# Four transformer layers with attention, feed-forward and mixture-of-experts blocks on 2048 tokens

A Trainium2 kernel in raw Bass, and a series of changes to it. Each change is traced through the code, then its result is given.

The kernel keeps the residual of 2048 tokens in `g.X` as 16 tiles of 128 tokens and runs twelve stages over it, an attention block between two feed-forward blocks in each of four layers. Each stage takes its buffers from the SBUF arena `AR` from offset 0 and uses eight PSUM banks, whose reuse is ordered by the tokens in `g.free`. Instructions are collected in one queue per engine; each bumps that engine's semaphore by 1 on completion, each DMA bumps its own by 16, and a token is a semaphore with a count to wait for. `barrier` makes every queue wait for the latest counts of the four compute engines after each stage. In `attn8` the scores of four heads at a time are built from three-way bf16 splits held in `SK`, and row maxima are computed some steps ahead of the exponentials; in `moe` eight experts are gated by `L2` and added into `g.X`.

## The inputs

The reference program's inputs, by name, type and shape:

~~~text
L0_attn_x: float32 [1, 2048, 128]
L0_attn_w_qkv: float32 [128, 384]
L0_attn_w_out: float32 [128, 128]
L0_attn_pos_bias: float32 [44, 16]
L0_attn_scale_embed: float32 [44, 8]
L0_attn_if_gain: float32 [16]
L0_ffn_w_gate: float32 [352, 128]
L0_ffn_w_up: float32 [352, 128]
L0_ffn_w_down: float32 [128, 352]
L1_attn_wq: float32 [128, 128]
L1_attn_bq: float32 [128]
L1_attn_wk: float32 [128, 128]
L1_attn_bk: float32 [128]
L1_attn_wv: float32 [128, 128]
L1_attn_bv: float32 [128]
L1_attn_wo: float32 [128, 128]
L1_attn_bo: float32 [128]
L1_ffn_wqkv: float32 [2, 128, 1536]
L1_ffn_q_scale: float32 [2, 64]
L1_ffn_k_scale: float32 [2, 64]
L1_ffn_wo: float32 [2, 512, 128]
L1_ffn_ln_g: float32 [2, 128]
L1_ffn_ln_b: float32 [2, 128]
L1_ffn_w1: float32 [2, 128, 682]
L1_ffn_b1: float32 [2, 682]
L1_ffn_w2: float32 [2, 341, 128]
L1_ffn_b2: float32 [2, 128]
L2_attn_Wq: float32 [128, 128]
L2_attn_bq: float32 [128]
L2_attn_Wk: float32 [128, 128]
L2_attn_bk: float32 [128]
L2_attn_Wv: float32 [128, 128]
L2_attn_bv: float32 [128]
L2_attn_Wo: float32 [128, 128]
L2_attn_bo: float32 [128]
L2_ffn_w_router: float32 [8, 128]
L2_ffn_w1: float32 [128, 2048]
L2_ffn_w2: float32 [2048, 128]
L3_attn_Wq: float32 [128, 128]
L3_attn_bq: float32 [128]
L3_attn_Wk: float32 [128, 128]
L3_attn_bk: float32 [128]
L3_attn_Wv: float32 [128, 128]
L3_attn_bv: float32 [128]
L3_attn_Wp: float32 [128, 128]
L3_attn_bp: float32 [128]
L3_attn_rel_bias_table: float32 [32, 16]
L3_ffn_Wr: float32 [128, 8]
L3_ffn_br: float32 [8]
L3_ffn_W1: float32 [8, 128, 512]
L3_ffn_b1: float32 [8, 512]
L3_ffn_W2: float32 [8, 512, 128]
L3_ffn_b2: float32 [8, 128]
~~~

## The kernel

This version passes the check below. Parts that the changes do not touch are left out, as marked.

~~~python
from contextlib import ExitStack
import numpy as np
import concourse.bass as bass
from concourse import mybir
ALU = mybir.AluOpType
ACT = mybir.ActivationFunctionType
AXX = mybir.AxisListType.X
F32 = mybir.dt.float32
BF16 = mybir.dt.bfloat16
I32 = mybir.dt.int32
N = 2048
NT = 16
OFFS = list(range(41)) + [128, 48, 192]
NJ = len(OFFS)
PAD = 192
NEG = -1.0e30
MAGIC = 1.5 * 2.0 ** 22
SPLIT = 2.0 ** 22 + 1.0
NSTAGE = 12
START = 0
def const_arrays():
    f = np.float32
    c = {}
    ident = np.eye(128, dtype=f)
    shift = np.zeros((128, 128), f)
    shift[np.arange(127), np.arange(1, 128)] = 1
    carry = np.zeros((128, 128), f)
    carry[127, 0] = 1
    blk = (np.arange(128)[:, None] // 8 == np.arange(16)[None, :]).astype(f)
    blk8 = (np.arange(128)[:, None] // 8 == np.arange(128)[None, :] // 8).astype(f)
    c["c_mats"] = np.concatenate([ident, ident[::-1], shift, carry, blk, blk8], axis=1)
    sel = np.zeros((2, 3, 16, 2, 128), f)
    for k in range(2):
        for h in range(16):
            sel[k, :, h, k, 8 * h:8 * h + 8] = 1
    c["c_sel"] = sel.reshape(96, 256)
    t = np.arange(128)[:, None, None] + 128 * np.arange(2)[None, :, None]
    c["c_lmask"] = np.where(t < np.array(OFFS)[None, None, :], f(NEG), f(0)).astype(f).reshape(128, 2 * NJ)
    p = np.arange(128)[:, None]
    k = np.arange(192)[None, :] - 64
    d = p - k
    band = np.where((d >= 0) & (d <= 64), f(0), f(NEG)).astype(f)
    first = np.where(k < 0, f(NEG), band).astype(f)
    c["c_band"] = np.concatenate([band, first], axis=1)
    half = np.arange(0, 64, 2, dtype=f)
    inv = (f(1) / np.power(f(10000), half / f(64))).astype(f)
    fr = np.arange(N, dtype=f)[:, None] * inv[None, :]
    base = (half + f(0.4 * 64)) / f(1.4 * 64)
    power = (np.arange(N, dtype=f) - f(N // 2)) / f(32)
    sc = np.power(base[None, :], power[:, None]).astype(f)
    co, si = np.cos(fr), np.sin(fr)
    rt = np.stack([np.concatenate([co * sc, co * sc], 1), np.concatenate([-si * sc, si * sc], 1),
                   np.concatenate([co / sc, co / sc], 1), np.concatenate([-si / sc, si / sc], 1)], 1)
    c["c_rot"] = np.ascontiguousarray(rt.astype(f).reshape(NT, 128, 256).transpose(1, 0, 2)).reshape(128, NT * 256)
    idx = (f(np.pi / 2) * np.arange(1, N + 1, dtype=f) / f(N)).astype(f)
    scs = np.stack([np.sin(idx), np.cos(idx)], 1).astype(f)
    c["c_sc"] = np.ascontiguousarray(scs.reshape(NT, 128, 2).transpose(1, 0, 2)).reshape(128, 32)
    lt = (np.arange(8)[None, :] < np.arange(8)[:, None]).astype(f).reshape(1, 64)
    eye = np.eye(8, dtype=f).reshape(1, 64)
    c["c_lt"] = np.repeat(np.concatenate([lt, eye], 1), 128, 0)
    ang = np.arange(N, dtype=f)[None, :] * (f(1) / np.power(f(10000), np.arange(0, 8, 2, dtype=f) / f(8))).astype(f)[:, None]
    co, si = np.cos(ang).astype(f), np.sin(ang).astype(f)
    c["c_rot8"] = np.tile(np.stack([np.concatenate([co, co]), np.concatenate([-si, si])], 1), (16, 1, 1)).astype(f)
    n = np.arange(0, 256)
    big = 16 + (np.log(np.maximum(n, 1).astype(f) / f(16)) / f(np.log(8.0)) * f(16)).astype(np.int32)
    bucket = np.where(n < 16, n, np.minimum(big, 31))
    hot = np.zeros((32, 2, 384), f)
    neg = np.zeros((16, 2, 384), f)
    for y in range(383):
        for v, dl in ((0, 255 - y), (1, y - 127)):
            if dl >= 0:
                hot[bucket[dl], v, y] += 1
                hot[31, v, y] -= 1
            else:
                neg[:, v, y] = NEG
    c["c_hot"] = hot.reshape(32, 768)
    c["c_neg"] = neg.reshape(16, 768)
    return c
class Queue:
    def __init__(self, sem):
        self.sem, self.count, self.items, self.waited = sem, 0, [], {}
    def wait(self, *tokens):
        for t in tokens:
            if not t:
                continue
            if isinstance(t, list):
                self.wait(*t)
            elif self.waited.get(t[0].num, 0) < t[1]:
                self.waited[t[0].num] = t[1]
                self.items.append(lambda e, t=t: e.wait_ge(t[0], t[1]))
    def do(self, fn, *tokens):
        self.wait(*tokens)
        self.count += 1
        self.items.append(lambda e: fn(e).then_inc(self.sem, 1))
        return (self.sem, self.count)
    def now(self):
        return (self.sem, self.count) if self.count else None
    def tt(self, o, a, b, op, *w):
        return self.do(lambda e: e.tensor_tensor(o, a, b, op), *w)
    def ts(self, o, a, s1, s2, op0, op1, *w):
        if op1 is None:
            return self.do(lambda e: e.tensor_scalar(o, a, s1, None, op0), *w)
        return self.do(lambda e: e.tensor_scalar(o, a, s1, s2, op0, op1), *w)
    def stt(self, o, a, s, b, op0, op1, *w):
        return self.do(lambda e: e.scalar_tensor_tensor(o, a, s, b, op0, op1), *w)
    def red(self, o, a, op, *w, neg=None, mag=None):
        return self.do(lambda e: e.tensor_reduce(o, a, AXX, op, negate=neg, apply_absolute_value=mag), *w)
    def copy(self, o, a, *w):
        return self.do(lambda e: e.tensor_copy(o, a), *w)
    def act(self, o, a, f, *w, bias=0.0, scale=1.0, acc=None):
        return self.do(lambda e: e.activation(o, a, f, bias=bias, scale=scale, accum_out=acc), *w)
    def fill(self, o, v, *w):
        return self.do(lambda e: e.memset(o, v), *w)
    def recip(self, o, a, *w):
        return self.do(lambda e: e.reciprocal(o, a), *w)
    def mm(self, parts, *w):
        def fn(e):
            for o, l, r, a, z in parts:
                last = e.matmul(o, l, r, start=a, stop=z, skip_group_check=True)
            return last
        return self.do(fn, *w)
    def tr(self, parts, ident, *w):
        def fn(e):
            for o, a in parts:
                k = a.shape[0]
                last = e.transpose(o, a, ident[0:k, 0:k])
            return last
        return self.do(fn, *w)
class DmaSem:
    def __init__(self, sem):
        self.sem, self.count = sem, 0
    def load(self, q, o, a, *w):
        q.wait(*w)
        self.count += 16
        q.items.append(lambda e: e.dma_start(o, a).then_inc(self.sem, 16))
        return (self.sem, self.count)
class Arena:
    def __init__(self, t, size):
        self.t, self.size, self.at = t, size, 0
    def f32(self, *shape, parts=128):
        n = int(np.prod(shape))
        a = self.t[0:parts, self.at:self.at + n]
        self.at += n + (n & 1)
        assert self.at <= self.size, ("arena", self.at, self.size)
        return shaped(a, shape)
    def bf16(self, *shape, parts=128):
        n = int(np.prod(shape))
        m = (n + 1) // 2
        a = self.t[0:parts, self.at:self.at + m].bitcast(BF16)
        self.at += m + (m & 1)
        assert self.at <= self.size, ("arena", self.at, self.size)
        return shaped(a[:, 0:n], shape)
def shaped(a, shape):
    if len(shape) == 1:
        return a
    names = "abcd"[:len(shape)]
    return a.rearrange("p (%s) -> p %s" % (" ".join(names), " ".join(names)),
                       **{x: s for x, s in zip(names[1:], shape[1:])})
def bc(a, shape, *at):
    for x in at:
        a = a.unsqueeze(x)
    return a.broadcast_to(list(shape))
class Prog:
    pass
def build(nc, I, out, scr, stop=NSTAGE):
    ctx = ExitStack()
    with ctx:
        def sb(name, n):
            return ctx.enter_context(nc.sbuf_tensor(name, [128, n], F32))
        def sem(name):
            return ctx.enter_context(nc.semaphore(name))
        g = Prog()
        g.I, g.scr = I, scr
        g.X = shaped(sb("X", 2048)[:, :], (NT, 128))
        g.XN = shaped(sb("XN", 2048)[:, :], (NT, 128))
        g.XT = sb("XT", 2052)
        g.C = sb("C", 128 * 4 + 16 + 128)
        g.identb = ctx.enter_context(nc.sbuf_tensor("identb", [128, 128], BF16))
        g.st = shaped(sb("st", 96)[:, :], (NT, 6))
        g.mv = shaped(sb("mv", 32)[:, :], (NT, 2))
        g.rs = sb("rs", 16)
        g.half = sb("halves", 16)
        g.wr = Arena(sb("WR", 4200), 4200)
        g.ar = Arena(sb("AR", 41500), 41500)
        ps = ctx.enter_context(nc.psum_tensor("ps", [128, 4096], F32))
        g.ps = ps
        g.bank = [ps[:, 512 * b:512 * b + 512] for b in range(8)]
        g.free = [None] * 8
        V, A, G, P, S = (Queue(sem(n)) for n in ("s_dve", "s_act", "s_pool", "s_pe", "s_sp"))
        g.V, g.A, g.G, g.P, g.S = V, A, G, P, S
        g.l0_ready = False
        g.d_x, g.d_c, g.d_w, g.d_out, g.d_scr, g.d_w2 = (
            DmaSem(sem(n)) for n in ("d_x", "d_c", "d_w", "d_out", "d_scr", "d_w2"))
        g.d_st = [DmaSem(sem("d_st%d" % i)) for i in range(2)]
        g.d_ms = [DmaSem(sem("d_ms%d" % i)) for i in range(4)]
        g.d_ps = [DmaSem(sem("d_ps%d" % i)) for i in range(2)]
        g.d_h, g.d_r, g.d_b = (DmaSem(sem(n)) for n in ("d_h", "d_r", "d_b"))
        g.t_x = g.d_x.load(S, g.X, I["L0_attn_x"])
        g.t_c = g.d_c.load(S, g.C[:, :], I["c_mats"])
        g.ident, g.anti, g.shift, g.carry = (g.C[:, 128 * i:128 * i + 128] for i in range(4))
        g.blk = g.C[:, 512:528]
        g.blk8 = g.C[:, 528:656]
        g.t_half = V.fill(g.half[:, :], -0.5)
        V.copy(g.identb[:, :], g.ident, g.t_c)
        barrier(g)
        stages = [l0_ffn, l0_attn, l0_ffn, l1_ffn, l1_attn, l1_ffn,
                  l2_ffn, l2_attn, l2_ffn, l3_ffn, l3_attn, l3_ffn]
        for n in range(START, stop):
            g.ar.at = 0
            g.stage = n
            stages[n](g)
            barrier(g)
        t = g.d_out.load(S, out, g.X, g.V.now(), g.A.now(), g.G.now())
        S.wait(t, *[(d.sem, d.count) for d in [g.d_scr] + g.d_ps])
        block = ctx.enter_context(nc.Block())
        @block.vector
        def _(e):
            for f in V.items:
                f(e)
        @block.scalar
        def _(e):
            for f in A.items:
                f(e)
        @block.gpsimd
        def _(e):
            for f in G.items:
                f(e)
        @block.tensor
        def _(e):
            for f in P.items:
                f(e)
        @block.sync
        def _(e):
            for f in S.items:
                f(e)
        assert max(q.count for q in (V, A, G, P, S)) < 60000
def barrier(g):
    tokens = [q.now() for q in (g.V, g.A, g.G, g.P)]
    for q in (g.V, g.A, g.G, g.P, g.S):
        q.wait(*tokens)
    g.free = [None] * 8
def normalize(g, src, dst, *w):
    V, G = g.V, g.G
    ts = [V.do(lambda e, i=i: e.bn_stats(g.st[:, i, :], src[:, i, :]), *w) for i in range(NT)]
    for i in range(NT):
        t = V.do(lambda e, i=i: e.bn_aggr(g.mv[:, i, :], g.st[:, i, :]), ts[i])
    t = V.ts(g.rs[:, :], g.mv[:, :, 1], 1e-5, None, ALU.add, None, t)
    t = G.tt(g.rs[:, :], g.rs[:, :], g.half[:, :], ALU.pow, t, g.t_half)
    return [V.ts(dst[:, i, :], src[:, i, :], g.mv[:, i, 0:1], g.rs[:, i:i + 1], ALU.subtract, ALU.mult, t)
            for i in range(NT)]
def turn(g, src, dst, ready, scale=None, bias=None, shifted=False, banks=(0, 1)):
    A, V, P = g.A, g.V, g.P
    out = []
    for c in range(4):
        b = banks[c % len(banks)]
        t = P.tr([(g.bank[b][:, 128 * k:128 * k + 128], src[:, 4 * c + k, :]) for k in range(4)],
                 g.ident, g.free[b], ready[4 * c:4 * c + 4])
        cols = slice(512 * c, 512 * c + 512)
        if shifted:
            a = A.act(dst[0:64, cols], g.bank[b][0:64, :], ACT.Copy, t)
            v = V.copy(dst[64:128, 512 * c + 1:512 * c + 513], g.bank[b][64:128, :], t)
            g.free[b] = [a, v]
            out.append([a, v])
        elif scale is not None:
            g.free[b] = A.act(dst[:, cols], g.bank[b], ACT.Identity, t, scale=scale, bias=bias)
            out.append(g.free[b])
        else:
            g.free[b] = A.act(dst[:, cols], g.bank[b], ACT.Copy, t)
            out.append(g.free[b])
    return out
def quant(g, dst, src, ng, m, *w):
    V, G = g.V, g.G
    a, b, c, s, r = m
    sh = [128, ng, 16]
    ai = c.bitcast(I32)
    t = V.red(s, src, ALU.max, *w, mag=True)
    t1 = V.ts(r, s, (1.0 / 6.0) * (1.0 + 2.0 ** -22), 1e-12, ALU.mult, ALU.max, t)
    ts = V.ts(s, s, 1.0 / 6.0, 1e-12, ALU.mult, ALU.max, t)
    t = V.recip(r, r, t1)
    t = V.tt(a, src, bc(r, sh, 2), ALU.mult, t)
    t2 = V.stt(b, a, SPLIT, a, ALU.mult, ALU.subtract, t)
    t3 = g.A.act(c, a, ACT.Abs, t)
    t3 = V.ts(ai, c, 1.0, None, ALU.is_lt, None, t3)
    t2 = V.stt(b, a, SPLIT, b, ALU.mult, ALU.subtract, t2)
    t4 = V.ts(a, a, MAGIC, -MAGIC, ALU.add, ALU.add, t2, t3)
    t = V.do(lambda e: e.copy_predicated(b, ai, a), t4)
    return V.tt(dst, b, bc(s, sh, 2), ALU.mult, t, ts)
def l0_ffn(g):
    V, A, G, P, S = g.V, g.A, g.G, g.P, g.S
    ar = g.ar
    if not g.l0_ready:
# ... lines 292 to 295 left out
        W = ar.f32(1120)
# ... lines 297 to 316 left out
    H = ar.f32(2, 4, 352)
    SG = ar.f32(2, 352)
    HT = ar.f32(2, 3, 512)
# ... lines 320 to 369 left out
def l0_attn(g):
    V, A, G, P, S = g.V, g.A, g.G, g.P, g.S
    ar = g.ar
    I = g.I
    W = ar.f32(512)
# ... lines 375 to 381 left out
    QT = ar.f32(2048)
    KT = ar.f32(PAD + 2048)
    VT = ar.f32(PAD + 2048)
    NPR, LS, LT = 12, 4, 8
    PR = ar.f32(7, 512)
    PV = ar.f32(8, 512)
    PR = [PR[:, i, :] for i in range(7)] + [g.XN[:, 4 * i:4 * i + 4, :].rearrange("p a b -> p (a b)") for i in range(4)]
    PV = [PV[:, i, :] for i in range(8)] + [g.XT[:, 512 * i:512 * i + 512] for i in range(4)]
    S8 = ar.f32(6, 512)
    SM = ar.f32(4, NJ, 16)
    mx = ar.f32(4, 16)
    sm = ar.f32(4, 16)
    EP = ar.bf16(4, NJ, 3, 16)
    ET = ar.bf16(2, NJ // 2, 512, parts=96)
    YT = ar.f32(512)
# ... lines 397 to 430 left out
        def product(j):
            s = f["npr"] % 11
            f["npr"] += 1
            q = G if s % 4 == 3 else V
            o = PAD + 512 * c - OFFS[j]
            made[j] = s, q.tt(PR[s], QT[:, 512 * c:512 * c + 512], KT[:, o:o + 512], ALU.mult,
                              tq[:c + 1], tk, prf[s])
# ... lines 438 to 473 left out
        def expo(k):
            t = V.tt(SM[:, k, :, :], SM[:, k, :, :], bc(mx[:, k, :], [128, NJ, 16], 1), ALU.subtract, tkn[k])
            tkn[k] = A.act(SM[:, k, :, :], SM[:, k, :, :], ACT.Exp, t)
        def norm(k):
            t = V.red(sm[:, k, :], SM[:, k, :, :].rearrange("p j h -> p h j"), ALU.add, tkn[k])
            t = V.recip(sm[:, k, :], sm[:, k, :], t)
            t = V.tt(sm[:, k, :], sm[:, k, :], gain, ALU.mult, t)
            t = V.tt(SM[:, k, :, :], SM[:, k, :, :], bc(sm[:, k, :], [128, NJ, 16], 1), ALU.mult, t)
            tkn[k] = A.act(EP[:, k, :, 0, :], SM[:, k, :, :], ACT.Copy, t, f["ep"])
        def split(k):
            t = G.tt(SM[:, k, :, :], SM[:, k, :, :], EP[:, k, :, 0, :], ALU.subtract, tkn[k])
            t1 = A.act(EP[:, k, :, 1, :], SM[:, k, :, :], ACT.Copy, t)
            tkn[k] = G.tt(EP[:, k, :, 2, :], SM[:, k, :, :], EP[:, k, :, 1, :], ALU.subtract, t, t1)
# ... lines 487 to 521 left out
        def through(j):
            s = j % NPR
            pvf[s - 1] = P.mm([(g.bank[7], W[:, 384:512], PV[s - 1], j == 1, j == NJ - 1)], pair[j],
                              g.free[7] if j == 1 else None)
        def close():
            t = A.act(YT, g.bank[7], ACT.Copy, pvf[(NJ - 1) % NPR - 1], f["yt"])
            g.free[7] = t
            f["yt"] = P.tr([(g.bank[4][:, 128 * k:128 * k + 128], YT[:, 128 * k:128 * k + 128]) for k in range(4)],
                           g.ident, t, g.free[4])
            xs = g.X[:, 4 * c:4 * c + 4, :].rearrange("p a b -> p (a b)")
            g.free[4] = V.tt(xs, g.bank[4], xs, ALU.add, f["yt"])
# ... lines 533 to 543 left out
def weave(*lists):
    order = sorted((a + (b - a) * (i + 0.5) / len(x), k, i) for k, (x, a, b) in enumerate(lists) for i in range(len(x)))
    for _, k, i in order:
        lists[k][0][i]()
def l1_ffn(g):
    V, A, G, P, S = g.V, g.A, g.G, g.P, g.S
    ar = g.ar
    I = g.I
# ... lines 552 to 559 left out
    XF = g.XN
    tx = tn
    for l in range(2):
        ar.at = mark
        g.wr.at = 0
        WQ = g.wr.f32(1536)
        WO = g.wr.f32(4, 128)
# ... lines 567 to 569 left out
        LG = g.wr.f32(2)
        B2 = g.wr.f32(128)
        QS = g.wr.f32(4, 64)
# ... lines 573 to 581 left out
        KTA = ar.f32(4, 64 + 2048)
        rq = ar.f32(NT, 256)
        QK = ar.f32(3, 1024)
        T2 = ar.f32(1024)
        SQ = ar.f32(1024)
        QT = ar.f32(3, 4, 128)
        VS = ar.f32(7, 512)
        VP = ar.f32(8, 512, parts=64)
# ... lines 590 to 592 left out
        PB = ar.f32(3, 8, 192)
        PT = ar.f32(2, 8, 128)
        PTP = ar.f32(2, 8, 128, parts=64)
        OT = ar.f32(2, 4, 128)
# ... lines 597 to 601 left out
        def bank():
            b = 4 + nbk[0] % 4
            nbk[0] += 1
            return b
# ... lines 606 to 620 left out
        def proj_q(i):
            proj(i, 0)
        def proj_k(i):
            proj(i, 1)
        def proj_v(i):
            proj(i, 2)
# ... lines 627 to 651 left out
        def turn_q(i):
            b = bank()
            t = P.tr([(g.bank[b][:, 128 * k:128 * k + 128], QK[:, i % 3, 128 * k:128 * k + 128]) for k in range(4)],
                     g.ident, g.free[b], qkr[i])
            qkfree[i % 3] = t
            g.free[b] = tqt[i] = A.act(QT[:, i % 3, :, :].rearrange("p a b -> p (a b)"), g.bank[b], ACT.Copy, t,
                                       qtfree[i % 3])
        def turn_k(i):
            b = bank()
            t = P.tr([(g.bank[b][:, 128 * k:128 * k + 128], QK[:, i % 3, 512 + 128 * k:640 + 128 * k]) for k in range(4)],
                     g.ident, g.free[b], qkr[i])
            qkfree[i % 3] = t
            g.free[b] = tkt[i] = A.act(KTA[:, :, 64 + 128 * i:192 + 128 * i],
                                       g.bank[b].rearrange("p (a b) -> p a b", a=4), ACT.Copy, t)
        def place():
            return {h: g.bank[2 * (h % 2) + h // 4][:, 192 * (h // 2 % 2):192 * (h // 2 % 2) + 192] for h in range(8)}
# ... lines 668 to 691 left out
        def exps0(i):
            exps(i, (0, 1, 2))
        def exps1(i):
            exps(i, (3, 4, 5))
        def exps2(i):
            exps(i, (6, 7))
        def divide(i):
            t = V.recip(rs[:, i % 3, :], rs[:, i % 3, :], te[i])
            tp[i] = V.tt(PB[:, i % 3, :, :], PB[:, i % 3, :, :], bc(rs[:, i % 3, :], [128, 8, 192], 2), ALU.mult, t)
# ... lines 701 to 714 left out
        def turn_weights0(i):
            turn_weights(i, 0)
        def turn_weights1(i):
            turn_weights(i, 1)
# ... lines 719 to 750 left out
        GS = ar.f32(2, 512)
        HT = ar.f32(3, 2048)
# ... lines 753 to 771 left out
        for c in range(4):
# ... lines 773 to 787 left out
            for k in range(4):
                i = 4 * c + k
                for m in range(3):
                    r = min(128, 341 - 128 * m)
                    parts.append((g.bank[6 + c % 2][:, 128 * k:128 * k + 128], HT[0:r, m, 128 * i:128 * i + 128],
                                  W2[0:r, m, :], m == 0, m == 2))
            t = P.mm(parts, th[c], g.free[6 + c % 2])
            xs = XF[:, 4 * c:4 * c + 4, :].rearrange("p a b -> p (a b)")
            g.free[6 + c % 2] = V.tt(xs, g.bank[6 + c % 2], xs, ALU.add, t, tb2)
        barrier(g)
        tx = [None] * 16
    V.stt(g.X, XF, 0.5, g.X, ALU.mult, ALU.add)
def attn8(g, pre, names, scale, causal):
    V, A, G, P, S = g.V, g.A, g.G, g.P, g.S
    ar = g.ar
    I = g.I
    W = ar.f32(6 if causal else 4, 128)
    bqk = ar.f32(4 if causal else 2)
    bvb = ar.f32(2, 128)
    for k in range(len(names)):
        g.d_w.load(S, W[:, k, :], I[pre + names[k]])
    g.d_w.load(S, bqk, I[pre + "bqk"])
    tw = g.d_w.load(S, bvb, I[pre + "bvo"])
    SK = ar.bf16(2, 2, 4, 2048)
    VV = ar.f32(NT, 16, 9)
    AO = g.XN
    MX = ar.f32(2, 4, 4, 4)
    MN = ar.f32(2, 16)
    MR = ar.f32(2, 16)
    MP = ar.bf16(2, 3, 16)
    MT = ar.bf16(2, 512)
    OT = ar.f32(2, 512)
    RD = ar.f32(2, 4, 4)
    thb = None
    if causal:
        HBB = ar.bf16(4, 16, 256)
        antib = ar.bf16(128)
        V.copy(antib, g.anti)
    mark = ar.at
    F = ar.f32(2, 512)
    R = ar.f32(2, 512)
    CP = ar.bf16(2, 3, 512)
    if causal:
        F2 = ar.f32(2, 512)
        HB = ar.f32(16, 256)
        g.wr.at = 0
        ROT = g.wr.f32(2, 2048)
        trot = g.d_r.load(S, ROT, I["c_rot8"])
    tn = normalize(g, g.X, g.XN)
    tT = turn(g, g.XN, g.XT, tn)
    ff = [None] * 2
    tscr = []
    for c in range(4):
        for k in range(2):
            b = 2 + k
            n = (2 * c + k) % 2
            t = P.mm([(g.bank[b], W[:, k, :], g.XT[:, 512 * c:512 * c + 512], True, True)], g.free[b], tT[c], tw)
            t = A.act(F[:, n, :], g.bank[b], ACT.Identity, t, ff[n], bias=bqk[:, k:k + 1])
            g.free[b] = t
            if causal:
                t2 = P.mm([(g.bank[b + 4], W[:, 4 + k, :], g.XT[:, 512 * c:512 * c + 512], True, True)],
                          g.free[b + 4])
                t2 = A.act(F2[:, n, :], g.bank[b + 4], ACT.Identity, t2, ff[n], bias=bqk[:, 2 + k:3 + k])
                g.free[b + 4] = t2
                t = V.tt(F[:, n, :], F[:, n, :], ROT[:, 0, 512 * c:512 * c + 512], ALU.mult, t, trot)
                t2 = V.tt(F2[:, n, :], F2[:, n, :], ROT[:, 1, 512 * c:512 * c + 512], ALU.mult, t2)
                t = V.tt(F[:, n, :], F[:, n, :], F2[:, n, :], ALU.add, t, t2)
            t1 = A.act(CP[:, n, 0, :], F[:, n, :], ACT.Copy, t)
            t = V.tt(R[:, n, :], F[:, n, :], CP[:, n, 0, :], ALU.subtract, t1)
            t2 = A.act(CP[:, n, 1, :], R[:, n, :], ACT.Copy, t)
            t = V.tt(CP[:, n, 2, :], R[:, n, :], CP[:, n, 1, :], ALU.subtract, t2)
            ff[n] = g.d_ps[n].load(S, g.scr["parts"][k, :, :, 512 * c:512 * c + 512].rearrange("a p t -> p a t"),
                                 CP[:, n, :, :], t)
            tscr.append(ff[n])
    tov = G.fill(VV[:, :, :, 8:9], 1.0)
    tvv = []
    for i in range(NT):
        b = 4 + i % 2
        t = P.mm([(g.bank[b][:, 0:128], g.XT[:, 128 * i:128 * i + 128], W[:, 2, :], True, True)], g.free[b], tT[i // 4])
        g.free[b] = V.tt(VV[:, i, :, 0:8], g.bank[b][:, 0:128].rearrange("p (h d) -> p h d", h=16),
                         bvb[:, 0, :].rearrange("p (h d) -> p h d", h=16), ALU.add, t, tw)
        tvv.append(g.free[b])
    if causal:
        hot = ar.f32(768, parts=32)
        neg = ar.f32(768, parts=16)
        tab = ar.f32(16, parts=32)
        g.d_b.load(S, hot, I["c_hot"])
        g.d_b.load(S, neg, I["c_neg"])
        t = g.d_b.load(S, tab, I["L3_attn_rel_bias_table"])
        t0 = P.mm([(g.bank[6][0:16, 0:384], tab, hot[:, 0:384], True, True)], t, g.free[6])
        t1 = P.mm([(g.bank[7][0:16, 0:384], tab, hot[:, 384:768], True, True)], g.free[7])
        t0 = V.tt(neg[:, 0:384], neg[:, 0:384], g.bank[6][0:16, 0:384], ALU.add, t0)
        t1 = V.tt(neg[:, 384:768], neg[:, 384:768], g.bank[7][0:16, 0:384], ALU.add, t1)
        g.free[6], g.free[7] = t0, t1
        t = g.d_scr.load(S, g.scr["bias"], neg, t0, t1)
        S.wait(t)
        src = g.scr["bias"]
        t = None
        for v in (1, 0):
            for h in range(16):
                ap = bass.AP(src.tensor, src.offset + h * 768 + v * 384, [[1, 128], [1, 256]])
                tl = g.d_h.load(S, HB[:, h, :], ap, t)
            t = thb = A.act(HBB[:, 3 * (1 - v), :, :], HB, ACT.Copy, tl)
            if v:
                t = V.tt(HB, HB, HBB[:, 0, :, :], ALU.subtract, t)
                t = A.act(HBB[:, 1, :, :], HB, ACT.Copy, t)
                t = V.tt(HBB[:, 2, :, :], HB, HBB[:, 1, :, :], ALU.subtract, t)
        thb = [t, thb]
    tall = [tscr[-1], tscr[-2]]
    PAIRS = [(0, 0), (0, 1), (1, 0), (1, 1), (0, 2), (2, 0), (1, 2), (2, 1), (2, 2)]
    tones, tzero = [], []
    for s in range(2):
        tones.append(V.fill(SK[64:67, s, 1, :, :], 1.0))
    tload = {}
    skf = [None, None]
    def load(gr):
        s = gr % 2
        S.wait(*tall, skf[s])
        S.wait(tones[s])
        for kind in range(2):
            for n, pr in enumerate(PAIRS):
                row = 8 * n if n < 8 else 67
                src = g.scr["parts"][kind, pr[kind], 32 * gr:32 * gr + 32, :].rearrange("(h d) t -> d h t", d=8)
                t = g.d_st[s].load(S, SK[row:row + 8, s, kind, :, :], src)
        tload[gr] = [t, V.fill(SK[64:67, s, 0, :, :].rearrange("p a b -> p (a b)").bitcast(F32), 0.0, skf[s])]
    barrier(g)
    ar.at = mark
    PB = ar.f32(4, 1024)
    load(0)
    load(1)
    mxf, mpf, otf = [None] * 2, [None] * 2, [None] * 2
    pbf = [None] * 4
    r1 = [0]
    npb = [0]
    tm = {}
    tpv = {}
    stages = [(gr, qc) for gr in range(4) for qc in range(4)]
    def max_parts(n, st):
        qc = stages[n][1]
        i = 4 * qc + st % 4
        keys = 128 * (i + 1) if causal else N
        return [(n, st, kc) for kc in range((keys + 511) // 512)]
    def max_step(n, st, kc):
        gr, qc = stages[n]
        s = gr % 2
        h, i = st // 4, 4 * qc + st % 4
        keys = 128 * (i + 1) if causal else N
        w = min(512, keys - 512 * kc)
        b = 5 + r1[0] % 3
        r1[0] += 1
        near = []
        if causal:
            lo, hi = max(128 * (i - 1), 512 * kc), min(128 * (i + 1), 512 * kc + w)
            if hi > lo:
                near = [(g.bank[b][:, lo - 512 * kc:hi - 512 * kc], antib,
                         HBB[:, 3, 4 * gr + h, lo - 128 * (i - 1):hi - 128 * (i - 1)], False, True)]
        parts = [(g.bank[b][:, 0:w], SK[0:75, s, 0, h, 128 * i:128 * i + 128],
                  SK[0:75, s, 1, h, 512 * kc:512 * kc + w], True, not near)]
        t = P.mm(parts + near, g.free[b], tload[gr], thb)
        g.free[b] = V.red(MX[:, n % 2, h, st % 4, kc:kc + 1], g.bank[b][:, 0:w], ALU.max, t, mxf[n % 2])
    def max_rows(n):
        gr, qc = stages[n]
        s = gr % 2
        q = n % 2
        last = V.now()
        if causal:
            nk = qc + 1
        else:
            nk = 4
        mv = MX[:, q, :, :, 0:nk].rearrange("p h i k -> p (h i) k")
        t = V.red(MN[:, q, :], mv, ALU.max, last, neg=True)
        mxf[q] = t
# ... lines 960 to 975 left out
    O = 4
    def exp_step(n, kt, us):
        gr, qc = stages[n]
        s = gr % 2
        lo = 0
        if causal:
            if kt > 4 * qc + 3:
                return
            lo = max(0, 128 * (kt - 4 * qc))
        w = 512 - lo
        for u in us:
            b = 2 * u
            ts = []
            for k in range(2):
                h = 2 * u + k
                o = g.bank[b + k][:, lo:512]
                near = []
                if causal:
                    a, z = max(128 * kt, 512 * qc), min(128 * kt + 256, 512 * qc + 512)
                    if z > a:
                        near = [(g.bank[b + k][:, a - 512 * qc:z - 512 * qc], antib,
                                 HBB[:, m, 4 * gr + h, a - 128 * kt:z - 128 * kt], False, m == 2)
                                for m in range(3)]
                ts.append(P.mm([(o, SK[0:75, s, 1, h, 128 * kt:128 * kt + 128],
                                 SK[0:75, s, 0, h, 512 * qc + lo:512 * qc + 512], True, not near)] + near,
                               g.free[b + k], tm[n], tload[gr], thb))
            x = npb[0] % 4
            npb[0] += 1
            src = g.ps[:, 512 * b:512 * b + 1024].rearrange("p (a b) -> p a b", a=2)[:, :, lo:512]
            dst = PB[:, x, :].rearrange("p (a b) -> p a b", a=2)[:, :, lo:512]
            te = A.act(dst, src, ACT.Exp, ts, pbf[x], scale=scale)
            g.free[b] = g.free[b + 1] = te
            pend.append((n, kt, u, x, te, lo))
    pend = []
    def pv():
        n, kt, u, x, te, lo = pend.pop(0)
        gr, qc = stages[n]
        last = (4 * qc + 3) if causal else NT - 1
        parts = []
        for k in range(2):
            h = 2 * u + k
            parts.append((g.bank[O][32 * h:32 * h + 9, lo:512], VV[:, kt, 4 * gr + h, :],
                          PB[:, x, 512 * k + lo:512 * k + 512], kt == 0, kt == last))
        t = P.mm(parts, te, g.free[O] if kt == 0 else None, tvv, tov)
        pbf[x] = t
        if kt == last and u == 1:
            finish(n, t)
    def finish(n, t):
        gr, qc = stages[n]
        q = n % 2
        if qc == 3:
            skf[gr % 2] = t
        t = V.copy(OT[:, q, :], g.bank[O], t, otf[q])
        g.free[O] = t
        b = 5 + r1[0] % 3
        r1[0] += 1
        t = P.tr([(g.bank[b][:, 128 * k:128 * k + 128], OT[:, q, 128 * k:128 * k + 128]) for k in range(4)],
                 g.ident, t, g.free[b])
        otf[q] = t
        v = g.bank[b].rearrange("p (i h d) -> p i h d", i=4, h=4)
        t = V.recip(RD[:, q, :, :], v[:, :, :, 8], t)
        for i in range(4):
            g.free[b] = V.tt(AO[:, 4 * qc + i, 32 * gr:32 * gr + 32].rearrange("p (h d) -> p h d", h=4),
                             v[:, i, :, 0:8], bc(RD[:, q, i, :], [128, 4, 8], 2), ALU.mult, t)
        if qc == 3 and gr + 2 < 4:
            load(gr + 2)
    V.fill(g.bank[O], 0.0)
    g.free[O] = V.now()
    lead = 40
    steps = [(n, kt, u) for n in range(16) for kt in range(4 * stages[n][1] + 4 if causal else 16) for u in range(2)]
    ahead = []
    at = 0.0
    for n in range(16):
        size = 2.0 * (4 * stages[n][1] + 4 if causal else 16)
        items = [x for st in range(16) for x in max_parts(n, st)]
        ahead += [(at + size * (k + 1) / len(items), max_step, x) for k, x in enumerate(items)]
        at += size
        ahead.append((at, max_rows, (n,)))
    done = 0
    def run_ahead(to):
        nonlocal done
        while done < len(ahead) and ahead[done][0] <= to:
            ahead[done][1](*ahead[done][2])
            done += 1
    run_ahead(lead)
    for j, x in enumerate(steps):
        exp_step(x[0], x[1], [x[2]])
        run_ahead(lead + j + 0.5)
        if len(pend) > 2:
            pv()
        run_ahead(lead + j + 1)
    while pend:
        pv()
    tao = [V.now()] * NT
    tb = G.tt(g.X, g.X, bc(bvb[:, 1, :], [128, NT, 128], 1), ALU.add, tw)
    tT = turn(g, AO, g.XT, tao)
    for c in range(4):
        b = 2 + c % 2
        t = P.mm([(g.bank[b][:, 128 * k:128 * k + 128], g.XT[:, 512 * c + 128 * k:512 * c + 128 * k + 128], W[:, 3, :],
                   True, True) for k in range(4)], tT[c], g.free[b])
        xs = g.X[:, 4 * c:4 * c + 4, :].rearrange("p a b -> p (a b)")
        g.free[b] = V.tt(xs, g.bank[b], xs, ALU.add, t, tb)
def l1_attn(g):
    attn8(g, "L1a_", ("wq", "wk", "wv", "wo"), 0.25, False)
def l3_attn(g):
    attn8(g, "L3a_", ("wq", "wk", "wv", "wo", "wqr", "wkr"), 8.0 ** -0.5, True)
def l2_attn(g):
    V, A, G, P, S = g.V, g.A, g.G, g.P, g.S
    ar = g.ar
    I = g.I
    W = ar.f32(4, 128)
# ... lines 1087 to 1092 left out
    g.d_w.load(S, bb, I["L2a_bb"])
    tw = g.d_w.load(S, sc, I["c_sc"])
    QT = ar.f32(2048)
    KV = ar.f32(2, 256)
    VO = ar.f32(NT, 130)
    KS = ar.f32(NT, 2, 128)
    R4 = ar.f32(2, 144)
    T1 = ar.f32(2, 144)
    T3 = ar.f32(2, 144)
    tn = normalize(g, g.X, g.XN)
    tT = turn(g, g.XN, g.XT, tn)
    to = G.fill(VO[:, :, 128:130], 1.0)
    tq = []
    for c in range(4):
        b = 2 + c % 2
        t = P.mm([(g.bank[b], W[:, 0, :], g.XT[:, 512 * c:512 * c + 512], True, True)], tT[c], g.free[b], tw)
        g.free[b] = A.act(QT[:, 512 * c:512 * c + 512], g.bank[b], ACT.Relu, t, bias=bq[:, 0:1])
        tq.append(g.free[b])
# ... lines 1111 to 1144 left out
    tb = G.tt(g.X, g.X, bc(bb[:, 2, :], [128, NT, 128], 1), ALU.add, tn, tw)
    g.P.wait(tk)
    tT = turn(g, g.XN, g.XT, tao)
    for c in range(4):
# ... lines 1149 to 1153 left out
def moe(g, nf, top2):
    V, A, G, P, S = g.V, g.A, g.G, g.P, g.S
    ar = g.ar
    I = g.I
# ... lines 1158 to 1160 left out
    WR = ar.f32(8)
    BR = ar.f32(8)
    LT = ar.f32(2, 8, 8)
# ... lines 1164 to 1166 left out
    if not top2:
        B1 = ar.f32(8, nf)
        B2 = ar.f32(128, parts=8)
        GT = ar.f32(2048, parts=8)
# ... lines 1171 to 1175 left out
    HT = ar.f32(nf, 2048)
    L = ar.f32(NT, 8)
    L2 = ar.f32(NT, 8)
    m = ar.f32(NT)
    BE = ar.f32(NT, 64)
    TM = ar.f32(NT, 64)
# ... lines 1182 to 1188 left out
    else:
        t = V.tt(L, lg, bc(BR, [128, NT, 8], 1), ALU.add, t, tw)
    g.free[2] = t
    s8, s88 = [128, NT, 8], [128, NT, 8, 8]
    t = V.red(m, L, ALU.max, t)
    t = V.tt(L, L, bc(m, s8, 2), ALU.subtract, t)
    t = A.act(L, L, ACT.Exp, t)
    t = V.red(m, L, ALU.add, t)
    t = V.recip(m, m, t)
    t = V.tt(L, L, bc(m, s8, 2), ALU.mult, t)
    be = BE.rearrange("p i (e j) -> p i e j", e=8)
    tm = TM.rearrange("p i (e j) -> p i e j", e=8)
    pe, pj = bc(L, s88, 3), bc(L, s88, 2)
    last = t
    for i in range(NT):
        t = V.tt(be[:, i], pj[:, i], pe[:, i], ALU.is_gt, last)
        t2 = V.tt(tm[:, i], pj[:, i], pe[:, i], ALU.is_equal)
    t = V.tt(TM, TM, bc(LT[:, 0, :, :].rearrange("p a b -> p (a b)"), [128, NT, 64], 1), ALU.mult, t2, tw)
    t = V.tt(BE, BE, TM, ALU.add, t)
    tr = V.red(L2.rearrange("p i e -> p (i e)"), BE.rearrange("p i (e j) -> p (i e) j", e=8), ALU.add, t)
    if top2:
        t = V.stt(L2, L2, 1.5, L, ALU.is_lt, ALU.mult, tr)
        t = V.red(m, L2, ALU.add, t)
        t = V.recip(m, m, t)
        t = V.ts(m, m, 0.5, None, ALU.mult, None, t)
        tg = V.tt(L2, L2, bc(m, s8, 2), ALU.mult, t)
    else:
        t = V.tt(BE, BE, bc(LT[:, 1, :, :].rearrange("p a b -> p (a b)"), [128, NT, 64], 1), ALU.add, tr)
        for i in range(NT):
            t2 = V.tt(tm[:, i], be[:, i], pj[:, i], ALU.mult, t)
        t2 = V.red(BE[:, :, 0:8], TM.rearrange("p i (e j) -> p i e j", e=8), ALU.add, t2, t)
        t3 = V.ts(BE[:, :, 8:16], L2, 0.5, None, ALU.is_lt, None, t)
        t = V.ts(BE[:, :, 0:8], BE[:, :, 0:8], 0.8, None, ALU.is_lt, None, t2)
        t = V.tt(BE[:, :, 0:8], BE[:, :, 0:8], BE[:, :, 8:16], ALU.max, t, t3)
        t = V.tt(L2, BE[:, :, 0:8], L, ALU.mult, t)
        tg = V.ts(L2, L2, 0.5, None, ALU.mult, None, t)
        tgt = []
        for c in range(4):
            b = c % 2
            t = P.tr([(g.bank[b][0:8, 128 * k:128 * k + 128], L2[:, 4 * c + k, :]) for k in range(4)], g.ident,
                     tg, g.free[b])
            g.free[b] = A.act(GT[:, 512 * c:512 * c + 512], g.bank[b][0:8, :], ACT.Copy, t)
            t = g.free[b]
            b = 6 + c % 2
            t = P.mm([(g.bank[b][:, 128 * k:128 * k + 128], GT[:, 512 * c + 128 * k:512 * c + 128 * k + 128], B2,
                       True, True) for k in range(4)], t, g.free[b])
            xs = g.X[:, 4 * c:4 * c + 4, :].rearrange("p a b -> p (a b)")
            g.free[b] = V.tt(xs, g.bank[b], xs, ALU.add, t, tn)
    hf = {}
    n = 0
    txs = [None] * NT
    for e in range(8):
        for c in range(4):
            th = []
            for m1 in range(nf):
                b = n % 4
                n += 1
                t = P.mm([(g.bank[b], W1[:, e, 128 * m1:128 * m1 + 128], g.XT[:, 512 * c:512 * c + 512], True, True)],
                         g.free[b], tw2)
                o = HT[:, m1, 512 * c:512 * c + 512]
                if top2:
                    t = A.act(o, g.bank[b], ACT.Gelu, t, hf.get((m1, c)))
                elif m1 % 2:
                    t = A.act(o, g.bank[b], ACT.Relu, t, hf.get((m1, c)), bias=B1[:, e, m1:m1 + 1])
                else:
                    t = V.ts(o, g.bank[b], B1[:, e, m1:m1 + 1], 0.0, ALU.add, ALU.max, t, hf.get((m1, c)))
                g.free[b] = t
                th.append(t)
            down = (e, c, th)
            if e or c:
                moe_down(g, prev, HT, W2, L2, nf, hf, tg, txs)
            prev = down
    moe_down(g, prev, HT, W2, L2, nf, hf, tg, txs)
def moe_down(g, what, HT, W2, L2, nf, hf, tg, txs):
    e, c, th = what
    b = 4 + (4 * e + c) % 4
    parts = []
    for k in range(4):
        for m1 in range(nf):
            parts.append((g.bank[b][:, 128 * k:128 * k + 128], HT[:, m1, 512 * c + 128 * k:512 * c + 128 * k + 128],
                          W2[:, e, m1, :], m1 == 0, m1 == nf - 1))
    t = g.P.mm(parts, th, g.free[b])
    for m1 in range(nf):
        hf[(m1, c)] = t
    for k in range(4):
        i = 4 * c + k
        txs[i] = g.V.stt(g.X[:, i, :], g.bank[b][:, 128 * k:128 * k + 128], L2[:, i, e:e + 1], g.X[:, i, :],
                         ALU.mult, ALU.add, t, tg, txs[i])
    g.free[b] = txs[4 * c + 3]
def l2_ffn(g):
    moe(g, 2, True)
def l3_ffn(g):
    moe(g, 4, False)
def lay_out(x):
    a = {k: np.ascontiguousarray(v) for k, v in x.items()}
    rep = lambda v: np.ascontiguousarray(np.broadcast_to(v, (128,) + v.shape))
    o = {}
    o["L0_attn_x"] = np.ascontiguousarray(a["L0_attn_x"].reshape(NT, 128, 128).transpose(1, 0, 2))
# ... lines 1287 to 1290 left out
    o["h_se"] = np.ascontiguousarray(np.tile(a["L0_attn_scale_embed"].T, (16, 1)))
    o["h_gain"] = rep(a["L0_attn_if_gain"])
    b1 = np.zeros((2, 6, 128), np.float32)
    for k in range(2):
        for m in range(3):
            r = min(128, 341 - 128 * m)
            b1[:, 3 * k + m, 0:r] = a["L1_ffn_b1"][:, 341 * k + 128 * m:341 * k + 128 * m + r]
    o["h_b1"] = np.ascontiguousarray(b1.transpose(0, 2, 1))
# ... lines 1299 to 1334 left out
def program(nc, arrays, stop=NSTAGE):
    named, I = {}, {}
    for name, v in arrays.items():
        named["in_" + name] = v
        I[name] = nc.dram_tensor("in_" + name, v.shape, mybir.dt.from_np(v.dtype), kind="ExternalInput").ap()
    out = nc.dram_tensor("out_0", (128, NT, 128), F32, kind="ExternalOutput").ap()
    scr = {"parts": nc.dram_tensor("scr_parts", (2, 3, 128, 2048), BF16, kind="Internal").ap(),
           "bias": nc.dram_tensor("scr_bias", (16, 768), F32, kind="Internal").ap()}
    build(nc, I, out, scr, stop)
    return named
# ... lines 1345 to 1353 left out
~~~

## The check

Each version is built for the chip and then run in the instruction-level simulator with its race detector on. The run must end, and the outputs must be finite and agree with the reference within bounds. A version can fail by a data race (a PSUM bank conflict among them), a semaphore race, a deadlock, NaN or inf, wrong values, a read of memory that it has not written, or a refusal by the build. The simulator fills memory that was never written with NaN and refuses most reads of bytes that still belong to an earlier tile.

## Change 1, to the kernel above

~~~diff
--- before.py
+++ after.py
@@ -868,10 +868,9 @@
                          bvb[:, 0, :].rearrange("p (h d) -> p h d", h=16), ALU.add, t, tw)
         tvv.append(g.free[b])
     if causal:
-        hot = ar.f32(768, parts=32)
-        neg = ar.f32(768, parts=16)
-        tab = ar.f32(16, parts=32)
-        g.d_b.load(S, hot, I["c_hot"])
+        xn = g.XN.rearrange("p a b -> p (a b)")
+        hot, neg, tab = xn[0:32, 0:768], xn[0:16, 768:1536], xn[0:32, 1536:1552]
+        g.d_b.load(S, hot, I["c_hot"], tT)
         g.d_b.load(S, neg, I["c_neg"])
         t = g.d_b.load(S, tab, I["L3_attn_rel_bias_table"])
         t0 = P.mm([(g.bank[6][0:16, 0:384], tab, hot[:, 0:384], True, True)], t, g.free[6])
~~~

The change places `hot`, `neg` and `tab` in `g.XN` instead of the arena, and makes the load of `hot` wait for `tT`. Two things are to be checked: whether the three loads start only after the transposes in `turn` have read `g.XN`, and whether the matmuls and the `d_scr` store have read these tables before `finish` writes `AO` over them.

The load of `hot` carries `tT`, so `S` waits for the four tokens from `turn` before it issues that DMA, and the loads of `neg` and `tab` stand behind the same waits. Each token is an `A.act` that waited for one `P.tr` of four tiles of `g.XN`, and 4 x 4 covers all 16. The transposes have thus finished reading before any table lands. The slices take columns 0-767, 768-1535 and 1536-1551 of 2048.

The third load's token asks for 80 on `d_b`, which is reached only when all three loads of 16 have landed. Both matmuls follow it, both `V.tt` into `neg` follow the matmuls, and the `d_scr` store waits for `t0` and `t1`. `S.wait(t)` then holds back every load of `HB` until the store is complete. The last `A.act` into `HBB` waits for those loads, and `barrier(g)` makes `V` wait for `A.now()` and `P.now()`. `finish` writes `AO` on `V` behind that barrier, so every read of the tables precedes it.

Verdict: it passes the check.

Result: the version passed the check.

## Change 2, to the kernel above

~~~diff
--- before.py
+++ after.py
@@ -1057,17 +1057,19 @@
         while done < len(ahead) and ahead[done][0] <= to:
             ahead[done][1](*ahead[done][2])
             done += 1
-    run_ahead(lead)
+    def lead(j):
+        return min(40, 9 + 2.75 * j if causal else 33 + j / 4)
+    run_ahead(lead(0))
     for j, x in enumerate(steps):
         exp_step(x[0], x[1], [x[2]])
-        run_ahead(lead + j + 0.5)
+        run_ahead(lead(j) + j + 0.5)
         if len(pend) > 2:
             pv()
-        run_ahead(lead + j + 1)
+        run_ahead(lead(j) + j + 1)
     while pend:
         pv()
     tao = [V.now()] * NT
-    tb = G.tt(g.X, g.X, bc(bvb[:, 1, :], [128, NT, 128], 1), ALU.add, tw)
+    tb = G.tt(g.X, g.X, bc(bvb[:, 1, :], [128, NT, 128], 1), ALU.add, tw, G.now())
     tT = turn(g, AO, g.XT, tao)
     for c in range(4):
         b = 2 + c % 2
@@ -1222,18 +1224,6 @@
         t = V.tt(BE[:, :, 0:8], BE[:, :, 0:8], BE[:, :, 8:16], ALU.max, t, t3)
         t = V.tt(L2, BE[:, :, 0:8], L, ALU.mult, t)
         tg = V.ts(L2, L2, 0.5, None, ALU.mult, None, t)
-        tgt = []
-        for c in range(4):
-            b = c % 2
-            t = P.tr([(g.bank[b][0:8, 128 * k:128 * k + 128], L2[:, 4 * c + k, :]) for k in range(4)], g.ident,
-                     tg, g.free[b])
-            g.free[b] = A.act(GT[:, 512 * c:512 * c + 512], g.bank[b][0:8, :], ACT.Copy, t)
-            t = g.free[b]
-            b = 6 + c % 2
-            t = P.mm([(g.bank[b][:, 128 * k:128 * k + 128], GT[:, 512 * c + 128 * k:512 * c + 128 * k + 128], B2,
-                       True, True) for k in range(4)], t, g.free[b])
-            xs = g.X[:, 4 * c:4 * c + 4, :].rearrange("p a b -> p (a b)")
-            g.free[b] = V.tt(xs, g.bank[b], xs, ALU.add, t, tn)
     hf = {}
     n = 0
     txs = [None] * NT
@@ -1248,7 +1238,7 @@
                 o = HT[:, m1, 512 * c:512 * c + 512]
                 if top2:
                     t = A.act(o, g.bank[b], ACT.Gelu, t, hf.get((m1, c)))
-                elif m1 % 2:
+                elif m1 % 2 or e == 0:
                     t = A.act(o, g.bank[b], ACT.Relu, t, hf.get((m1, c)), bias=B1[:, e, m1:m1 + 1])
                 else:
                     t = V.ts(o, g.bank[b], B1[:, e, m1:m1 + 1], 0.0, ALU.add, ALU.max, t, hf.get((m1, c)))
@@ -1259,6 +1249,18 @@
                 moe_down(g, prev, HT, W2, L2, nf, hf, tg, txs)
             prev = down
     moe_down(g, prev, HT, W2, L2, nf, hf, tg, txs)
+    if not top2:
+        for c in range(4):
+            b = c % 2
+            t = P.tr([(g.bank[b][0:8, 128 * k:128 * k + 128], L2[:, 4 * c + k, :]) for k in range(4)], g.ident,
+                     tg, g.free[b])
+            g.free[b] = A.act(GT[:, 512 * c:512 * c + 512], g.bank[b][0:8, :], ACT.Copy, t)
+            t = g.free[b]
+            b = 6 + c % 2
+            t = P.mm([(g.bank[b][:, 128 * k:128 * k + 128], GT[:, 512 * c + 128 * k:512 * c + 128 * k + 128], B2,
+                       True, True) for k in range(4)], t, g.free[b])
+            xs = g.X[:, 4 * c:4 * c + 4, :].rearrange("p a b -> p (a b)")
+            g.free[b] = V.tt(xs, g.bank[b], xs, ALU.add, t, txs[4 * c:4 * c + 4])
 def moe_down(g, what, HT, W2, L2, nf, hf, tg, txs):
     e, c, th = what
     b = 4 + (4 * e + c) % 4
~~~

The change makes `lead` a function of the step, adds `G.now()` to the waits of `tb`, gives expert 0's hidden tiles to the scalar engine in `l3_ffn`, and moves the `B2` term after the expert loop. Two things are to be checked: whether `max_rows(n)` is always emitted before stage n's first `exp_step`, and whether the moved adds to `g.X` follow every `moe_down` update of the same tiles.

`max_rows(n)` carries as threshold the end of stage n's `size` steps. When stage n begins at step j, `run_ahead` was last called with `lead(j - 1) + j`, so `lead(j - 1)` must be at least `size`; for stage 0, `lead(0)` must be. Without `causal`, `size` is 32 and `lead` starts at 33 and grows. With it, the sizes are 8, 16, 24 and 32: `lead(0)` is 9, `lead(7)` is 28.25, and from step 12 `lead` is 40. Each condition holds, and since `lead` never passes 40, nothing is emitted earlier than with the constant.

The 32nd `moe_down` directly precedes the moved loop, and every call renews `txs` for its four tiles. The add for block `c` waits for `txs[4 * c:4 * c + 4]`, which are expert 7's updates; each of those waited for expert 6's. Its matmul into bank 6 or 7 waits for `g.free`, again a token of `V`.

The old loop is gone, so `B2` enters once. `ACT.Relu` with bias equals add and max, and `tb` only waits for more.

Verdict: it passes the check.

Result: the version passed the check.

## Change 3, on top of change 1

~~~diff
--- before.py
+++ after.py
@@ -18,6 +18,7 @@
 SPLIT = 2.0 ** 22 + 1.0
 NSTAGE = 12
 START = 0
+ONES = float(np.frombuffer(np.array([0x3F803F80], np.uint32).tobytes(), np.float32)[0])
 def const_arrays():
     f = np.float32
     c = {}
@@ -193,7 +194,7 @@
             DmaSem(sem(n)) for n in ("d_x", "d_c", "d_w", "d_out", "d_scr", "d_w2"))
         g.d_st = [DmaSem(sem("d_st%d" % i)) for i in range(2)]
         g.d_ms = [DmaSem(sem("d_ms%d" % i)) for i in range(4)]
-        g.d_ps = [DmaSem(sem("d_ps%d" % i)) for i in range(2)]
+        g.d_ps = [DmaSem(sem("d_ps%d" % i)) for i in range(4)]
         g.d_h, g.d_r, g.d_b = (DmaSem(sem(n)) for n in ("d_h", "d_r", "d_b"))
         g.t_x = g.d_x.load(S, g.X, I["L0_attn_x"])
         g.t_c = g.d_c.load(S, g.C[:, :], I["c_mats"])
@@ -241,13 +242,26 @@
     g.free = [None] * 8
 def normalize(g, src, dst, *w):
     V, G = g.V, g.G
-    ts = [V.do(lambda e, i=i: e.bn_stats(g.st[:, i, :], src[:, i, :]), *w) for i in range(NT)]
-    for i in range(NT):
-        t = V.do(lambda e, i=i: e.bn_aggr(g.mv[:, i, :], g.st[:, i, :]), ts[i])
-    t = V.ts(g.rs[:, :], g.mv[:, :, 1], 1e-5, None, ALU.add, None, t)
-    t = G.tt(g.rs[:, :], g.rs[:, :], g.half[:, :], ALU.pow, t, g.t_half)
-    return [V.ts(dst[:, i, :], src[:, i, :], g.mv[:, i, 0:1], g.rs[:, i:i + 1], ALU.subtract, ALU.mult, t)
-            for i in range(NT)]
+    ready = {}
+    out = []
+    def statistics(c):
+        tiles = range(4 * c, 4 * c + 4)
+        ts = [V.do(lambda e, i=i: e.bn_stats(g.st[:, i, :], src[:, i, :]), *w) for i in tiles]
+        for i, t in zip(tiles, ts):
+            t = V.do(lambda e, i=i: e.bn_aggr(g.mv[:, i, :], g.st[:, i, :]), t)
+        cols = slice(4 * c, 4 * c + 4)
+        t = V.ts(g.rs[:, cols], g.mv[:, cols, 1], 1e-5, None, ALU.add, None, t)
+        ready[c] = G.tt(g.rs[:, cols], g.rs[:, cols], g.half[:, cols], ALU.pow, t, g.t_half)
+    def apply(c):
+        for i in range(4 * c, 4 * c + 4):
+            out.append(V.ts(dst[:, i, :], src[:, i, :], g.mv[:, i, 0:1], g.rs[:, i:i + 1], ALU.subtract, ALU.mult,
+                            ready[c]))
+    statistics(0)
+    for c in range(1, 4):
+        statistics(c)
+        apply(c - 1)
+    apply(3)
+    return out
 def turn(g, src, dst, ready, scale=None, bias=None, shifted=False, banks=(0, 1)):
     A, V, P = g.A, g.V, g.P
     out = []
@@ -824,23 +838,28 @@
         antib = ar.bf16(128)
         V.copy(antib, g.anti)
     mark = ar.at
-    F = ar.f32(2, 512)
-    R = ar.f32(2, 512)
-    CP = ar.bf16(2, 3, 512)
+    ring = 3 if causal else 4
+    F = ar.f32(ring, 512)
+    R = ar.f32(ring, 512)
+    CP = ar.bf16(ring, 3, 512)
+    tones = []
+    for s in range(2):
+        for kind, v in ((1, ONES), (0, 0.0)):
+            tones.append(G.fill(SK[64:67, s, kind, :, :].rearrange("p a b -> p (a b)").bitcast(F32), v, G.now()))
     if causal:
-        F2 = ar.f32(2, 512)
+        F2 = ar.f32(ring, 512)
         HB = ar.f32(16, 256)
         g.wr.at = 0
         ROT = g.wr.f32(2, 2048)
         trot = g.d_r.load(S, ROT, I["c_rot8"])
     tn = normalize(g, g.X, g.XN)
     tT = turn(g, g.XN, g.XT, tn)
-    ff = [None] * 2
+    ff = [None] * ring
     tscr = []
     for c in range(4):
         for k in range(2):
             b = 2 + k
-            n = (2 * c + k) % 2
+            n = (2 * c + k) % ring
             t = P.mm([(g.bank[b], W[:, k, :], g.XT[:, 512 * c:512 * c + 512], True, True)], g.free[b], tT[c], tw)
             t = A.act(F[:, n, :], g.bank[b], ACT.Identity, t, ff[n], bias=bqk[:, k:k + 1])
             g.free[b] = t
@@ -859,9 +878,10 @@
             ff[n] = g.d_ps[n].load(S, g.scr["parts"][k, :, :, 512 * c:512 * c + 512].rearrange("a p t -> p a t"),
                                  CP[:, n, :, :], t)
             tscr.append(ff[n])
-    tov = G.fill(VV[:, :, :, 8:9], 1.0)
+    tall = tscr[-ring:]
+    tov = G.fill(VV[:, :, :, 8:9], 1.0, G.now())
     tvv = []
-    for i in range(NT):
+    def project_v(i):
         b = 4 + i % 2
         t = P.mm([(g.bank[b][:, 0:128], g.XT[:, 128 * i:128 * i + 128], W[:, 2, :], True, True)], g.free[b], tT[i // 4])
         g.free[b] = V.tt(VV[:, i, :, 0:8], g.bank[b][:, 0:128].rearrange("p (h d) -> p h d", h=16),
@@ -892,30 +912,27 @@
                 t = A.act(HBB[:, 1, :, :], HB, ACT.Copy, t)
                 t = V.tt(HBB[:, 2, :, :], HB, HBB[:, 1, :, :], ALU.subtract, t)
         thb = [t, thb]
-    tall = [tscr[-1], tscr[-2]]
     PAIRS = [(0, 0), (0, 1), (1, 0), (1, 1), (0, 2), (2, 0), (1, 2), (2, 1), (2, 2)]
-    tones, tzero = [], []
-    for s in range(2):
-        tones.append(V.fill(SK[64:67, s, 1, :, :], 1.0))
     tload = {}
     skf = [None, None]
     def load(gr):
         s = gr % 2
         S.wait(*tall, skf[s])
-        S.wait(tones[s])
+        S.wait(tones[2 * s + 1])
         for kind in range(2):
             for n, pr in enumerate(PAIRS):
                 row = 8 * n if n < 8 else 67
                 src = g.scr["parts"][kind, pr[kind], 32 * gr:32 * gr + 32, :].rearrange("(h d) t -> d h t", d=8)
                 t = g.d_st[s].load(S, SK[row:row + 8, s, kind, :, :], src)
-        tload[gr] = [t, V.fill(SK[64:67, s, 0, :, :].rearrange("p a b -> p (a b)").bitcast(F32), 0.0, skf[s])]
-    barrier(g)
-    ar.at = mark
-    PB = ar.f32(4, 1024)
+        tload[gr] = [t, tones[2 * s + 1]] if gr < 2 else [
+            t, G.fill(SK[64:67, s, 0, :, :].rearrange("p a b -> p (a b)").bitcast(F32), 0.0, skf[s])]
+    PB = HB.rearrange("p a b -> p (a b)").rearrange("p (a b) -> p a b", a=4) if causal else ar.f32(4, 1024)
     load(0)
+    for i in range(NT):
+        project_v(i)
     load(1)
     mxf, mpf, otf = [None] * 2, [None] * 2, [None] * 2
-    pbf = [None] * 4
+    pbf = [thb] * 4
     r1 = [0]
     npb = [0]
     tm = {}
@@ -1040,7 +1057,6 @@
             load(gr + 2)
     V.fill(g.bank[O], 0.0)
     g.free[O] = V.now()
-    lead = 40
     steps = [(n, kt, u) for n in range(16) for kt in range(4 * stages[n][1] + 4 if causal else 16) for u in range(2)]
     ahead = []
     at = 0.0
@@ -1056,13 +1072,15 @@
         while done < len(ahead) and ahead[done][0] <= to:
             ahead[done][1](*ahead[done][2])
             done += 1
-    run_ahead(lead)
+    def lead(j):
+        return min(40, 9 + 2.75 * j if causal else 33 + j / 4)
+    run_ahead(lead(0))
     for j, x in enumerate(steps):
         exp_step(x[0], x[1], [x[2]])
-        run_ahead(lead + j + 0.5)
+        run_ahead(lead(j) + j + 0.5)
         if len(pend) > 2:
             pv()
-        run_ahead(lead + j + 1)
+        run_ahead(lead(j) + j + 1)
     while pend:
         pv()
     tao = [V.now()] * NT
~~~

The change splits `normalize` into chunks, deepens the `F`/`R`/`CP` rings, moves the constant fills of `SK` to `G`, drops `attn8`'s barrier, puts causal `PB` in `HB`, and ramps `lead`. Two things are to be checked: whether `PB` is first written only after the last read of `HB`, and whether `s_pool` reaches each count in issue order when `G` instructions follow fills without `G.now()`.

`pbf` starts as `[thb] * 4`, and `thb` holds the last `A.act` that reads `HB`, the one for `v` = 0. The reload of `HB` before it waited for the subtraction that last read the old contents. The first exponential into `PB` waits for `pbf[x]`, so it follows every read of `HB`.

The four fills of `SK[64:67, ...]` now stand on `G` ahead of `normalize`. Each waits for `G.now()`, so fills 2 to 4 follow their predecessors. The next instruction on `G` is the `pow` of `statistics(0)`, which waits for `t` and `g.t_half`, both counts of `s_dve`. Nothing makes it wait for fill 4. The Trainium skill's GPSIMD page says that consecutive Pool instructions are no barrier between the Q7 cores and that core 0 also reaches partitions 64-79. If core 0 serves the three-partition fill, while core 4, the owner of 64-79, writes them in the 128-partition `pow`, both cores can write there at once.

`V.fill(g.bank[O], 0.0)`, which lost its barrier, is a second fault, and `tb` lacks a wait for the last `SK` fill; both come later than `normalize`.

Verdict: it fails with a data race.

Result: the version failed with a data race.

~~~text
RaceCondition: Serialization hazard (Pool instruction with Q7 core 0 writing SBUF partitions 64-79 then Pool instruction with Q7 core 4 writing SBUF partitions 64-79): the earlier instruction is Pool instruction #356 and engine Pool is only synchronized with Pool instructions through #355 when the current instruction issues; two Q7 cores both reading, or both writing, the same 16 SBUF partitions at the same time can corrupt data and hang the Pool engine (seen on trn2 hardware). Make the Pool engine wait for the earlier instruction's completion before it issues the current one.
Earlier instruction:
I-17391 :  PL Memset wait:S[s_pool]>=350 out=[dt.float32@AR_set+2664962:[[41500, 3], [1, 4096]]] mode=Const constant=0  update:S[s_pool]++1
Current instruction:
[cut]
~~~

## Change 4, to the kernel above

~~~diff
--- before.py
+++ after.py
@@ -193,7 +193,7 @@
             DmaSem(sem(n)) for n in ("d_x", "d_c", "d_w", "d_out", "d_scr", "d_w2"))
         g.d_st = [DmaSem(sem("d_st%d" % i)) for i in range(2)]
         g.d_ms = [DmaSem(sem("d_ms%d" % i)) for i in range(4)]
-        g.d_ps = [DmaSem(sem("d_ps%d" % i)) for i in range(2)]
+        g.d_ps = [DmaSem(sem("d_ps%d" % i)) for i in range(4)]
         g.d_h, g.d_r, g.d_b = (DmaSem(sem(n)) for n in ("d_h", "d_r", "d_b"))
         g.t_x = g.d_x.load(S, g.X, I["L0_attn_x"])
         g.t_c = g.d_c.load(S, g.C[:, :], I["c_mats"])
@@ -241,13 +241,26 @@
     g.free = [None] * 8
 def normalize(g, src, dst, *w):
     V, G = g.V, g.G
-    ts = [V.do(lambda e, i=i: e.bn_stats(g.st[:, i, :], src[:, i, :]), *w) for i in range(NT)]
-    for i in range(NT):
-        t = V.do(lambda e, i=i: e.bn_aggr(g.mv[:, i, :], g.st[:, i, :]), ts[i])
-    t = V.ts(g.rs[:, :], g.mv[:, :, 1], 1e-5, None, ALU.add, None, t)
-    t = G.tt(g.rs[:, :], g.rs[:, :], g.half[:, :], ALU.pow, t, g.t_half)
-    return [V.ts(dst[:, i, :], src[:, i, :], g.mv[:, i, 0:1], g.rs[:, i:i + 1], ALU.subtract, ALU.mult, t)
-            for i in range(NT)]
+    ready = {}
+    out = []
+    def statistics(c):
+        tiles = range(4 * c, 4 * c + 4)
+        ts = [V.do(lambda e, i=i: e.bn_stats(g.st[:, i, :], src[:, i, :]), *w) for i in tiles]
+        for i, t in zip(tiles, ts):
+            t = V.do(lambda e, i=i: e.bn_aggr(g.mv[:, i, :], g.st[:, i, :]), t)
+        cols = slice(4 * c, 4 * c + 4)
+        t = V.ts(g.rs[:, cols], g.mv[:, cols, 1], 1e-5, None, ALU.add, None, t)
+        ready[c] = G.tt(g.rs[:, cols], g.rs[:, cols], g.half[:, cols], ALU.pow, t, g.t_half)
+    def apply(c):
+        for i in range(4 * c, 4 * c + 4):
+            out.append(V.ts(dst[:, i, :], src[:, i, :], g.mv[:, i, 0:1], g.rs[:, i:i + 1], ALU.subtract, ALU.mult,
+                            ready[c]))
+    statistics(0)
+    for c in range(1, 4):
+        statistics(c)
+        apply(c - 1)
+    apply(3)
+    return out
 def turn(g, src, dst, ready, scale=None, bias=None, shifted=False, banks=(0, 1)):
     A, V, P = g.A, g.V, g.P
     out = []
~~~

The change computes `normalize` in four chunks of four tiles, starting each chunk's statistics before the previous chunk is applied, and allocates four `d_ps` semaphores instead of two. Two things are to be checked: whether each `apply(c)` reads `g.mv` and `g.rs` columns whose writes `ready[c]` covers, and whether the returned list keeps the tile order that `turn` slices by.

`statistics(c)` issues four `bn_stats` and four `bn_aggr` on `V`, each `bn_aggr` waiting for its own tile's statistics. The `V.ts` into `g.rs[:, cols]` waits for the last `bn_aggr`, whose count on `s_dve` lies above the other three. The `pow` on `G` over the same four columns waits for that `V.ts`, and its token is `ready[c]`. `apply(c)` waits for `ready[c]`, so the chunk's four columns of `g.mv` and of `g.rs` are complete when it reads them. The chunk started in between touches four other columns of `g.st`, `g.mv` and `g.rs`. No circle arises: the `pow` of chunk c - 1 waits for a `V.ts` that stands on `V` before `apply(c - 1)`.

The calls run `apply(0)`, `apply(1)`, `apply(2)`, `apply(3)`, and each appends tiles 4c to 4c + 3, so `out` holds 16 tokens in tile order. `turn` takes `ready[4 * c:4 * c + 4]` for the same four tiles.

The two added `d_ps` semaphores stay at count 0, and `Queue.wait` emits nothing when 0 < 0 is false.

Verdict: it passes the check.

Result: the version passed the check.
